# A change to a kernel

A Trainium2 kernel in raw Bass. Each change is traced through the code before it is run; then its result is given, and at the end why.

## The inputs

From the reference program:

~~~python
kernel_name = 'mk_gps_d1_gnn_r8_794c06'
~~~

The reference program's inputs, by name, type and shape:

~~~text
x: float32 [6250, 256]
src: int32 [100000]
dst: int32 [100000]
edge_attr_16: float32 [100000, 16]
edge_attr_4: float32 [100000, 4]
L0_gnn_W_n: float32 [256, 256]
L0_gnn_attn_l: float32 [8, 32, 4]
L0_gnn_attn_r: float32 [8, 32, 4]
L0_gnn_attn_m: float32 [8, 16, 4]
L0_mix_w_qkv: float32 [1536, 256]
L0_mix_w_out: float32 [256, 512]
L0_mix_b_out: float32 [256]
L0_ffn_router_w: float32 [8, 256]
L0_ffn_w1: float32 [8, 682, 256]
L0_ffn_w2: float32 [8, 256, 682]
L0_ffn_w3: float32 [8, 682, 256]
~~~

## The kernel

This version passes the check below. Parts that the changes do not touch are left out, as marked.

~~~python
from contextlib import ExitStack
import numpy as np
import concourse.bass as bass
from concourse import mybir
P = 128
F32 = mybir.dt.float32
I32 = mybir.dt.int32
ALU = mybir.AluOpType
ACT = mybir.ActivationFunctionType
AX = mybir.AxisListType
ds = bass.ds
NODES, DIM = 6250, 256
EDGES, EPRO, TYPES = 100000, 16, 4
GHEADS, GDIM = 8, 32
MHEADS, MDIM = 8, 64
INNER = MHEADS * MDIM
# ... lines 17 to 20 left out
NT = 2 * -(-NODES // (2 * P))
NP = NT * P
KC = DIM // P
ET = 7
GROUP = ET * P
NG = 4 * -(-EDGES // (4 * GROUP))
# ... lines 27 to 29 left out
NWIN = NT - 1
HT = GHEADS * TYPES
ROW = DIM + HT
AGG = DIM + GHEADS
HC = 6
HW = -(-HID // HC)
HP = HC * HW
SENT = DIM + 2
BLK = 2 * P
CAP = NP + BLK
NBLK = 2 * -(-((2 * NODES + EXPERTS * (BLK - 1)) // BLK) // 2)
TRASH = float(1 << 20)
def build(nc, x, src, dst, dst_first, dst_last, dst_head, dst_tail, dst_before, dst_after, dst_cols, mask, epro,
          w_n, w_nT, attn_lr, attn_m, w_kvT, w_q, w_oT, b_out, router, w1T, w3T, w2T, out):
    xnT_d = nc.dram_tensor("xn_transposed", [NT, P, KC * P], F32).ap()
    table = nc.dram_tensor("node_table", [NP, ROW], F32).ap()
    er_table = nc.dram_tensor("right_scores", [NP, HT], F32).ap()
    pens_d = nc.dram_tensor("chain_penalties", [NG + 2, 4 * P], F32).ap()
    agg_d = nc.dram_tensor("aggregate", [2 * NP, AGG], F32)
    with ExitStack() as ctx:
        ident = ctx.enter_context(nc.sbuf_tensor("ident", [P, P], F32))
        iota_row = ctx.enter_context(nc.sbuf_tensor("iota_row", [P, P], F32))
        iota_col = ctx.enter_context(nc.sbuf_tensor("iota_col", [P, 1], F32))
        zeros = ctx.enter_context(nc.sbuf_tensor("zeros", [P, 512], F32))
# ... lines 54 to 69 stand in the diff
def tools(nc, ctx, tag):
    def sb(name, shape, dt=F32):
        return ctx.enter_context(nc.sbuf_tensor(f"{tag}_{name}", shape, dt))
    def ps(name):
        return ctx.enter_context(nc.psum_tensor(f"{tag}_{name}", [P, 512], F32))
    taken = []
    ctx.callback(lambda: (nc.clear_and_free_semaphores(taken), nc.all_engine_barrier()))
    def sem(name):
        taken.append(nc.alloc_semaphore(f"{tag}_{name}"))
        return taken[-1]
    passed = sem("passed")
    def hold(eng):
        eng.sem_inc(passed, 1)
    def sems(name, n=2):
        return [sem(f"{name}{j}") for j in range(n)]
    return sb, ps, sem, sems, hold
def constants(nc, ident, iota_row, iota_col, zeros, eps_col):
    with ExitStack() as ctx:
        sb, ps, sem, sems, hold = tools(nc, ctx, "const")
        row_i, col_i = sb("row_i", [P, P], I32), sb("col_i", [P, 1], I32)
        blank, counted = sem("blank"), sem("counted")
        block = ctx.enter_context(nc.Block())
        @block.gpsimd
        def _(pool):
            pool.memset(zeros[:, :], 0.0)
            pool.memset(eps_col[:, :], EPS)
            pool.memset(ident[:, :], 0.0).then_inc(blank, 1)
            pool.iota(row_i[:, :], [[1, P]], base=0, channel_multiplier=0).then_inc(counted, 1)
            pool.iota(col_i[:, :], [[1, 1]], base=0, channel_multiplier=1).then_inc(counted, 1)
            pool.wait_ge(blank, 1)
            pool.affine_select(out=ident[:, :], in_=ident[:, :], compare_op=ALU.not_equal, fill=1.0,
                               base=0, pattern=[[-1, P]], channel_multiplier=1)
        @block.vector
        def _(dve):
# ... lines 104 to 143 stand in the diff
                    pool.wait_ge(xT_ok[b], i + 1)
                    pool.dma_start(xnT_d[ds(t, 1), :, :].rearrange("o p n -> (o p) n"),
                                   xT[:, b, :, :].rearrange("p k n -> p (k n)")).then_inc(stored[b], 16)
                    pool.wait_ge(proj_ok[b], i + 1)
# ... lines 148 to 249 stand in the diff
            dve.tensor_scalar(wmean[:, :], wmean[:, :], 1.0 / MDIM, None, ALU.mult).then_inc(centre, 1)
# ... lines 251 to 274 stand in the diff
            pd = pdots[:, :].rearrange("p (q n) -> p q n", q=PAIRS)
            for h in range(2):
                s = slice(h * MDIM, (h + 1) * MDIM)
# ... lines 278 to 306 stand in the diff
                for q in range(PAIRS):
# ... lines 308 to 339 stand in the diff
          ident, iota_row, iota_col, zeros, table, er_table, pens_d, agg_d):
    GA = NG + 2
    H, TT = GHEADS, TYPES
    with ExitStack() as ctx:
        sb, ps, sem, sems, hold = tools(nc, ctx, "edge")
        src_all, dst_i, dstf = sb("src_all", [P, NG, ET], I32), sb("dst_i", [P, NG, ET], I32), sb("dstf", [P, NG, ET])
        mask_all = sb("mask_all", [P, NG, ET, TT])
        first_i, last_i = sb("first_i", [P, GA], I32), sb("last_i", [P, GA], I32)
        first_f, wcol, span, last_ind = sb("first_f", [P, GA]), sb("wcol", [P, GA]), sb("span", [P, GA]), sb("last_ind", [P, GA])
        rel = sb("rel", [P, NG, ET])
        widest_f, widest = sb("widest_f", [P, 1]), sb("widest", [P, 1], I32)
        pen_prev, pen_next, pen_head, pen_tail = (sb(n, [P, GA, ET]) for n in ("pprev", "pnext", "phead", "ptail"))
        chain_i, chain_f = sb("chain_i", [GA, 4, P], I32), sb("chain_f", [GA, 4, P])
        chain_eq, chain_pen = sb("chain_eq", [GA, 3, P]), sb("chain_pen", [GA, 4, P])
        e0 = sb("e0", [1, P])
        wneg, one, gap = sb("wneg", [P, GA]), sb("one", [P, 1]), sb("gap", [WINDOW, 2, GROUP])
        dstb, oht, oh = sb("dstb", [P, 2, GROUP], I32), sb("oht", [P, 2, GROUP]), sb("oh", [P, 2, ET, P])
        erw, pens = sb("erw", [P, 2, HT]), sb("pens", [H, 2, 4, P])
# ... lines 358 to 360 left out
        z, e, f1, b1, m, m2, q = (sb(n, [P, 2, w]) for n, w in (("z", ET * HT), ("e", H * ET), ("f1", H * ET), ("b1", H * ET),
# ... lines 362 to 364 left out
        fd, fac, cs = sb("fd", [1, 2, H]), sb("fac", [1, 2, H]), sb("cs", [1, 2, AGG])
        osum = sb("osum", [P, 2, AGG])
        pR, pA, pO, pC = [ps("R0"), ps("R1")], [ps("A0"), ps("A1")], [ps("O0"), ps("O1")], ps("C")
        pB = ps("B")
        indices_in, chain_in, small_in = sem("indices_in"), sem("chain_in"), sem("small_in")
        pre, chained, pens_stored = sem("pre"), sem("chained"), sem("pens_stored")
        ready = sem("ready")
        cols_in, feats_in, pens_in, oht_ok, oh_ok, r_done, z_ok, zm_ok, s_ok, e_ok, f_ok, b_ok, m_ok, tails_up = (
            sems(n) for n in ("cols_in", "feats_in", "pens_in", "oht", "oh", "r_done", "z", "zm", "s", "e", "f", "b", "m", "tails_up"))
        seed_ok, rscan_ok, lscan_ok, c_ok, d_ok, cd_up, uc_ok, ud_ok, m2_ok, m3_ok, q_ok, fd_ok, fac_ok, cs_ok = (
            sems(n) for n in ("seed", "rscan", "lscan", "c", "d", "cd_up", "uc", "ud", "m2", "m3", "q", "fd", "fac", "cs"))
        gap_ok = sems("gap")
        penx_ok, osum_ok, stored, carry_up = (sems(n) for n in ("penx", "osum", "stored", "carry_up"))
        idx_ok, gathered, p_ok, msg_ok, out_done = (sems(n, NBUF) for n in ("idx", "gathered", "p", "msg", "out_done"))
# ... lines 379 to 384 left out
        def wait_sums_of_two_before(eng, i, b):
            eng.wait_ge(out_done[(b + 2) % 4], i + b // 2)
        narrow = ExitStack()
        block = narrow.enter_context(nc.Block())
        @block.sync
        def _(sp):
            sp.dma_start(src_all[:, :, :], src).then_inc(indices_in, 16)
            sp.dma_start(dst_i[:, :, :], dst).then_inc(indices_in, 16)
            sp.dma_start(first_i[:, :], dst_first.to_broadcast([P, GA])).then_inc(indices_in, 16)
            sp.dma_start(last_i[:, :], dst_last.to_broadcast([P, GA])).then_inc(indices_in, 16)
# ... lines 395 to 402 left out
            def load(g, c, u):
                w = sp.value_load(dst_first[0:1, ds(g, 1)], min_val=0, max_val=NP - P)
                sp.wait_ge(oht_ok[c], u)
                hold(sp)
                sp.dma_start(dstb[:, c, :], dst_cols[ds(g, 1), :].to_broadcast([P, GROUP])).then_inc(cols_in[c], 16)
                sp.wait_ge(r_done[c], u)
                hold(sp)
                sp.dma_start(oht[WINDOW:P, c, :], epro[:, ds(g * GROUP, GROUP)]).then_inc(feats_in[c], 16)
                sp.dma_start(erw[0:WINDOW, c, :], er_table[ds(w, WINDOW), :]).then_inc(feats_in[c], 16)
                sp.wait_ge(c_ok[c], u)
                sp.wait_ge(d_ok[c], u)
                hold(sp)
                sp.dma_start(pens[:, c, :, :], pens_d[ds(g, 1), :].rearrange("g (k p) -> g k p", k=4)
                             .to_broadcast([H, 4, P])).then_inc(pens_in[c], 16)
            def store(g, c, u):
                w = sp.value_load(dst_first[0:1, ds(g, 1)], min_val=0, max_val=NP - P)
                sp.wait_ge(osum_ok[c], u + 1)
                hold(sp)
                sp.wait_ge(stored[1 - c], 16 * (u + c))
                hold(sp)
                sp.dma_start(agg_d[ds(w, P), :], osum[:, c, :]).then_inc(stored[c], 16)
            load(0, 0, 0)
            load(1, 1, 0)
            @turns(sp, NG // 4)
            def _(i):
                for b in range(4):
                    g, c, u = 4 * i + b, b % 2, 2 * i + b // 2
                    if not (is_first(i) and b < 2):
                        store(g - 2, c, u - 1)
                    load(g + 2, c, u + 1)
            for c in range(2):
                store(NG - 2 + c, c, NG // 2 - 1)
            for c in range(2):
                sp.wait_ge(stored[c], 16 * (NG // 2))
# ... lines 437 to 440 left out
        def _(pool):
            pool.wait_ge(indices_in, 64)
            @turns(pool, NG // 4)
            def _(i):
                for b in range(4):
                    g = 4 * i + b
                    pool.wait_ge(out_done[b], i)
                    pool.tensor_copy(idx[:, b, :], src_all[:, ds(g, 1), :].rearrange("p o t -> p (o t)")).then_inc(idx_ok[b], 1)
                    pool.wait_ge(idx_ok[b], i + 1)
                    hold(pool)
                    for t in range(ET):
                        pool.indirect_dma_start(G[:, b, t, :], None, table, bass.IndirectOffsetOnAxis(idx[:, b, t:t + 1], 0)
                                                ).then_inc(gathered[b], 16)
        @block.vector
        def _(dve):
# ... lines 456 to 465 left out
            then(dve.tensor_tensor(span[:, :], span[:, :], first_f[:, :], ALU.subtract))
            then(dve.tensor_reduce(widest_f[:, :], span[:, :], AX.X, ALU.max))
# ... lines 468 to 470 left out
            then(dve.tensor_scalar(wneg[:, :], wcol[:, :], -1.0, None, ALU.mult))
            then(dve.memset(one[:, :], 1.0))
            then(dve.tensor_tensor(rel[:, :, :], dstf[:, :, :], first_f[:, 0:NG].rearrange("p (g o) -> p g o", o=1)
                                   .to_broadcast([P, NG, ET]), ALU.subtract))
# ... lines 475 to 478 left out
            then(dve.tensor_tensor(pen_head[:, 0:NG, :], dstf[:, :, :], dstf[:, :, 0:1].to_broadcast([P, NG, ET]), ALU.is_equal))
# ... lines 480 to 496 left out
            def step(i, b, front, back):
# ... lines 498 to 502 left out
                if front:
                    dve.wait_ge(gathered[b], 16 * ET * (i + 1))
                    dve.wait_ge(r_done[c], u + 1)
                    dve.tensor_tensor(z[:, c, :].rearrange("p (t n) -> p t n", t=ET), G[:, b, :, DIM:ROW],
                                      pR[c][:, 0:ET * HT].rearrange("p (t n) -> p t n", t=ET), ALU.add).then_inc(z_ok[c], 1)
# ... lines 508 to 513 left out
                if front:
                    mk = mask_all[:, ds(g, 1), :, :].rearrange("p o t (h y) -> p (o t) h y", h=1).to_broadcast([P, ET, H, TT])
                    dve.wait_ge(z_ok[c], u + 1)
                    dve.tensor_tensor(z4, z4, mk, ALU.mult).then_inc(zm_ok[c], 1)
                if back:
                    dve.wait_ge(uc_ok[cp], up + 1)
                    dve.wait_ge(m_ok[cp], up + 1)
                    dve.tensor_tensor(m2[:, cp, :], m[:, cp, :], uc[:, cp, :], ALU.max).then_inc(m2_ok[cp], 1)
                if front:
                    dve.wait_ge(zm_ok[c], u + 1)
                    dve.tensor_reduce(e[:, c, :].rearrange("p (h t) -> p t h", h=H), z4, AX.X, ALU.add).then_inc(s_ok[c], 1)
# ... lines 525 to 528 left out
                if front:
                    dve.wait_ge(s_ok[c], u + 1)
                    dve.scalar_tensor_tensor(e[:, c, :], e[:, c, :], SLOPE, e[:, c, :], ALU.mult, ALU.max).then_inc(e_ok[c], 1)
                if back:
                    dve.wait_ge(m3_ok[cp], up + 1)
                    dve.tensor_tensor(q[:, cp, :], e[:, cp, :], m3[:, cp, :], ALU.subtract).then_inc(q_ok[cp], 1)
                    dve.tensor_tensor(fd[:, cp, :], pB[0:1, cp * 2 * H:cp * 2 * H + H], m_ht[4][0:1, :, 0], ALU.subtract).then_inc(fd_ok[cp], 1)
                if front:
# ... lines 537 to 541 left out
                    dve.tensor_tensor(m[:, c, :], f1[:, c, :], b1[:, c, :], ALU.max).then_inc(m_ok[c], 1)
                if back:
                    g4 = G[:, bp, :, 0:DIM].rearrange("p t (h d) -> p t h d", h=H)
                    dve.wait_ge(p_ok[bp], ip + 1)
                    dve.tensor_tensor(g4, g4, G[:, bp, :, DIM:AGG].rearrange("p t (h o) -> p t h o", o=1)
                                      .to_broadcast([P, ET, H, GDIM]), ALU.mult).then_inc(msg_ok[bp], 1)
# ... lines 548 to 569 left out
                if back:
# ... lines 571 to 574 left out
                    dve.tensor_tensor(cs[:, cp, 0:DIM].rearrange("p (h d) -> p h d", h=H), pC[0:1, 0:DIM].rearrange("p (h d) -> p h d", h=H),
                                      fac[:, cp, :].rearrange("p (h o) -> p h o", o=1).to_broadcast([1, H, GDIM]), ALU.mult).then_inc(cs_ok[cp], 1)
                    dve.tensor_tensor(cs[:, cp, DIM:AGG], pC[0:1, DIM:AGG], fac[:, cp, :], ALU.mult).then_inc(cs_ok[cp], 1)
            @turns(dve, NG // 4)
            def _(i):
                for b in range(4):
                    step(i, b, True, not (is_first(i) and b == 0))
            step(NG // 4, 0, False, True)
        @block.scalar
        def _(act):
            act.wait_ge(ready, 1)
            def one_hot_nodes(i, b):
                g, c, u = place(i, b)
                act.wait_ge(cols_in[c], 16 * u + 16)
                act.activation(gap[:, c, :], dstb[0:WINDOW, c, :], ACT.Abs, bias=wneg[0:WINDOW, ds(g, 1)]).then_inc(gap_ok[c], 1)
                act.wait_ge(gap_ok[c], u + 1)
                act.wait_ge(r_done[c], u)
                act.activation(oht[0:WINDOW, c, :], gap[:, c, :], ACT.Relu, bias=one[0:WINDOW, 0:1], scale=-1.0).then_inc(oht_ok[c], 1)
# ... lines 593 to 626 left out
            def _(i):
                for b in range(4):
                    step(i, b, True, not (is_first(i) and b < 1), not (is_first(i) and b < 2))
# ... lines 630 to 632 left out
        def _(pe):
            pe.wait_ge(ready, 1)
            pe.wait_ge(small_in, 48)
            def scores(i, b):
# ... lines 637 to 640 left out
                for t in range(ET):
                    last = pe.matmul(pR[c][:, t * HT:(t + 1) * HT], oht[:, c, t * P:(t + 1) * P], erw[:, c, :], start=True, stop=True)
# ... lines 643 to 690 left out
            def _(i):
                for b in range(4):
                    step(i, b, True, not (is_first(i) and b < 1), not (is_first(i) and b < 2))
# ... lines 694 to 699 left out
def edges_of_wide_groups(nc, widest, src_all, dst_i, dst_first, rel, span, mask_all, edge_pens, e0, features, erw, pens,
# ... lines 701 to 703 left out
    with ExitStack() as ctx:
        sb, ps, sem, sems, hold = tools(nc, ctx, "wide")
# ... lines 706 to 713 left out
        cleared, loaded, gathered, indexed, edge_scores, spread = (
            sem(n) for n in ("cleared", "loaded", "gathered", "indexed", "edge_scores", "spread"))
        scored, scanned, tails_up, chain_scanned, turned, turned_back, shifted, scaled, weighted, fac_ok, fd_ok = (
            sem(n) for n in ("scored", "scanned", "tails_up", "chain_scanned", "turned", "turned_back", "shifted", "scaled",
                             "weighted", "fac", "fd"))
        messages, carried_ok, oh_ok, moved, summed, kept_ok, last_up, stored, osum_ok = (
            sem(n) for n in ("messages", "carried", "oh", "moved", "summed", "kept", "last_up", "stored", "osum"))
        block = ctx.enter_context(nc.Block())
# ... lines 722 to 904 left out
def feed_forward(nc, x, xnT_d, agg_d, mix, b_out, router, w1T, w3T, w2T, ident, eps_col, zeros, out):
    E = EXPERTS
# ... lines 907 to 914 left out
def combine(nc, x, xnT_d, agg_d, mix, b_out, router, ident, eps_col, x2_d, sent_d, counts):
    E = EXPERTS
    with ExitStack() as ctx:
        sb, ps, sem, sems, hold = tools(nc, ctx, "comb")
        xt, ag, xT = sb("x", [P, 2, DIM]), sb("agg", [P, 2, AGG]), sb("xT", [P, 2, KC * P])
        bias, rw, iota8 = sb("bias", [P, DIM]), sb("rw", [P, KC, E]), sb("iota8", [P, E])
# ... lines 921 to 923 left out
        stats, mv, sd, rs = sb("stats", [P, 2, 6]), sb("mv", [P, 2, 2]), sb("sd", [P, 2]), sb("rs", [P, 2])
        xn, xT2 = sb("xn", [P, 2, DIM]), sb("xT2", [P, 2, KC * P])
# ... lines 926 to 929 left out
        pm, pT, pl = [ps("m0"), ps("m1")], [ps("T0"), ps("T1")], [ps("l0"), ps("l1")]
        const_in, counted, iota_ok = sem("const_in"), sem("counted"), sem("iota_ok")
        tile_in, mixed, turned, xT2_ok, routed, stored, sd_ok, x2_ok, xn_ok, mv_ok, pr_ok, nm_ok, lg_ok = (
# ... lines 933 to 942 left out
        block = ctx.enter_context(nc.Block())
        @block.sync
        def _(sp):
            sp.dma_start(bias[:, :], b_out.to_broadcast([P, DIM])).then_inc(const_in, 16)
            sp.dma_start(rw[:, :, :], router.rearrange("(k p) e -> p k e", p=P)).then_inc(const_in, 16)
            @turns(sp, NT // 2)
            def _(i):
                for b in range(2):
                    t = 2 * i + b
                    sp.wait_ge(x2_ok[b], i)
                    hold(sp)
                    sp.dma_start(xt[:, b, :], x[ds(t * P, P), :]).then_inc(tile_in[b], 16)
                    sp.dma_start(ag[:, b, :], agg_d[ds(t * P, P), :]).then_inc(tile_in[b], 16)
                    sp.dma_start(xT[:, b, :], xnT_d[ds(t, 1), :, :].rearrange("o p n -> (o p) n")).then_inc(tile_in[b], 16)
# ... lines 957 to 967 left out
            def _(i):
                for b in range(2):
                    t = 2 * i + b
                    pool.wait_ge(x2_ok[b], i + 1)
                    pool.dma_start(x2_d[ds(t * P, P), :], x2[:, b, :]).then_inc(stored[b], 16)
                    pool.wait_ge(slot_ok[b], i + 1)
                    pool.wait_ge(rows_ok[b], 3 * i + 3)
                    hold(pool)
                    for k in range(2):
                        pool.indirect_dma_start(sent_d, bass.IndirectOffsetOnAxis(slot_i[:, b, k:k + 1], 0), rows[:, b, k, :], None,
                                                bounds_check=E * CAP - 1, oob_is_err=False).then_inc(sent[b], 16)
# ... lines 979 to 1060 left out
        def _(act):
            @turns(act, NT // 2)
            def _(i):
                for b in range(2):
                    act.wait_ge(mv_ok[b], i + 1)
                    act.activation(sd[:, b:b + 1], mv[:, b, 1:2], ACT.Sqrt, bias=eps_col[:, 0:1]).then_inc(sd_ok[b], 1)
                    act.wait_ge(turned[b], i + 1)
                    act.wait_ge(stored[b], 16 * i)
                    act.activation(xT2[:, b, :], pT[b][:, 0:KC * P], ACT.Copy).then_inc(xT2_ok[b], 1)
                    act.wait_ge(sent[b], 32 * i)
                    act.activation(rows[:, b, :, 0:DIM], xn[:, b, :].rearrange("p (o n) -> p o n", o=1).to_broadcast([P, 2, DIM]),
                                   ACT.Copy).then_inc(rows_ok[b], 1)
                    act.wait_ge(nm_ok[b], i + 1)
                    act.activation(pr[:, b, :], lg[:, b, :], ACT.Exp, bias=nm[:, b:b + 1]).then_inc(pr_ok[b], 1)
        @block.tensor
        def _(pe):
# ... lines 1077 to 1079 left out
            def _(i):
                for b in range(2):
                    pe.wait_ge(tile_in[b], 48 * i + 48)
                    pe.wait_ge(x2_ok[b], i)
                    for k in range(KC):
                        last = pe.matmul(pm[b][:, 0:DIM], xT[:, b, k * P:(k + 1) * P], mix[:, k, :], start=(k == 0), stop=(k == KC - 1))
# ... lines 1086 to 1088 left out
                    for k in range(KC):
                        last = pe.transpose(pT[b][:, k * P:(k + 1) * P], xn[:, b, k * P:(k + 1) * P], ident[:, :])
# ... lines 1091 to 1093 left out
                    for k in range(KC):
                        last = pe.matmul(pl[b][:, 0:E], xT2[:, b, k * P:(k + 1) * P], rw[:, k, :], start=(k == 0), stop=(k == KC - 1))
# ... lines 1096 to 1100 left out
def experts(nc, sent_d, counts, w1T, w3T, w2T, ident, zeros, y_d):
    E, TB = EXPERTS, BLK // P
    with ExitStack() as ctx:
        sb, ps, sem, sems, hold = tools(nc, ctx, "ffn")
        w1, w3, w2 = sb("w1", [P, 2, KC, HP]), sb("w3", [P, 2, KC, HP]), sb("w2", [HW, 2, HC, DIM])
        xr, xT, y = sb("xr", [P, 2, TB, SENT]), sb("xT", [P, 2, KC, BLK]), sb("y", [P, 2, TB, DIM])
# ... lines 1107 to 1115 left out
        ph1, ph3, py, pT = [ps("h1a"), ps("h1b")], [ps("h3a"), ps("h3b")], [ps("ya"), ps("yb")], [ps("Ta"), ps("Tb")]
        counted, own, table_ok, filled = sem("counted"), sem("own"), sem("table_ok"), sem("filled")
        w_in, x_in, turned, xT_ok, y_up, y_ok, stored = (sems(n) for n in ("w_in", "x_in", "turned", "xT", "y_up", "y", "stored"))
# ... lines 1119 to 1121 left out
        block = ctx.enter_context(nc.Block())
        @block.gpsimd
        def _(pool):
            pool.iota(cap_i[:, :], [[CAP, E]], base=0, channel_multiplier=0).then_inc(counted, 1)
            pool.iota(step_i[:, :], [[BLK, J]], base=0, channel_multiplier=0).then_inc(counted, 1)
            pool.iota(blk_i[:, :], [[1, NBLK]], base=0, channel_multiplier=0).then_inc(counted, 1)
            pool.iota(filler[:, :, DIM:DIM + 1].bitcast(I32), [[0, TB], [0, 1]], base=2 * NP, channel_multiplier=0).then_inc(counted, 1)
            @turns(pool, NBLK // 2)
            def _(i):
                for b in range(2):
                    pool.wait_ge(y_ok[b], TB * i + TB)
                    hold(pool)
                    for tt in range(TB):
                        pool.indirect_dma_start(y_d, bass.IndirectOffsetOnAxis(xr[:, b, tt, DIM:DIM + 1].bitcast(I32), 0),
                                                y[:, b, tt, :], None, bounds_check=2 * NODES - 1, oob_is_err=False).then_inc(stored[b], 16)
            for b in range(2):
                pool.wait_ge(stored[b], 16 * TB * (NBLK // 2))
# ... lines 1139 to 1211 left out
        def _(act):
            def transposed(i, b):
                act.wait_ge(turned[b], i + 1)
                act.activation(xT[:, b, :, :].rearrange("p k n -> p (k n)"), pT[b][:, :], ACT.Copy).then_inc(xT_ok[b], 1)
            @turns(act, NBLK // 2)
            def _(i):
                for b in range(2):
                    transposed(i, b)
                    for g in range(3):
                        q = (3 * b + g) % 2
                        nq = 3 * i + (3 * b + g) // 2
                        act.wait_ge(h_up[q], nq + 1)
                        act.activation(s1[:, q, :, :].rearrange("p c n -> p (c n)"), ph1[q][0:HW, :], ACT.Silu).then_inc(s_ok[q], 1)
        @block.tensor
        def _(pe):
            def transposes(i, b):
                pe.wait_ge(x_in[b], 16 * i + 16)
                pe.wait_ge(xT_ok[b], i)
                for k in range(KC):
                    for tt in range(TB):
                        last = pe.transpose(pT[b][:, k * BLK + tt * P:k * BLK + (tt + 1) * P], xr[:, b, tt, k * P:(k + 1) * P], ident[:, :])
                last.then_inc(turned[b], 1)
            def hidden(i, b, g):
                q = (3 * b + g) % 2
                for w, p in ((w1, ph1), (w3, ph3)):
                    for m in range(2):
                        for k in range(KC):
                            c0 = (2 * g + m) * HW
                            last = pe.matmul(p[q][0:HW, m * BLK:(m + 1) * BLK], w[:, b, k, c0:c0 + HW], xT[:, b, k, :],
                                             start=(k == 0), stop=(k == KC - 1))
                last.then_inc(h_up[q], 1)
            def outputs(s, b, g):
                pe.wait_ge(h_ok[g], s + 1)
                for tt in range(TB):
                    for m in range(2):
                        last = pe.matmul(py[tt][:, 0:DIM], h[:, g, m, tt * P:(tt + 1) * P], w2[:, b, 2 * g + m, :],
# ... lines 1248 to 1270 left out
def finish(nc, x2_d, y_d, out):
    W = 4
    whole = NODES // (W * P)
    spans = [(r, min(P, NODES - r)) for r in range(whole * W * P, NODES, P)]
    with ExitStack() as ctx:
        sb, ps, sem, sems, hold = tools(nc, ctx, "fin")
        xt, yt, ys = sb("x", [P, 2, W, DIM]), sb("y", [P, 2, W, 2, DIM]), sb("ys", [P, 2, W, DIM])
        tile_in, sum_ok, done, stored = (sems(n) for n in ("tile_in", "sum", "done", "stored"))
        block = ctx.enter_context(nc.Block())
        steps = [(j * W * P, W, P) for j in range(whole)] + [(r, 1, n) for r, n in spans]
        @block.sync
        def _(sp):
            for j, (r, w, n) in enumerate(steps):
                b = j % 2
                sp.wait_ge(stored[b], 16 * (j // 2))
                sp.dma_start(xt[0:n, b, 0:w, :], x2_d[r:r + w * n, :].rearrange("(p w) d -> p w d", w=w)).then_inc(tile_in[b], 16)
                sp.dma_start(yt[0:n, b, 0:w, :, :], y_d[2 * r:2 * (r + w * n), :].rearrange("(p w k) d -> p w k d", w=w, k=2)).then_inc(tile_in[b], 16)
        @block.vector
        def _(dve):
            for j, (r, w, n) in enumerate(steps):
                b = j % 2
                dve.wait_ge(tile_in[b], 32 * (j // 2) + 32)
                dve.wait_ge(stored[b], 16 * (j // 2))
                dve.tensor_tensor(ys[0:n, b, 0:w, :], yt[0:n, b, 0:w, 0, :], yt[0:n, b, 0:w, 1, :], ALU.add).then_inc(sum_ok[b], 1)
                dve.wait_ge(sum_ok[b], j // 2 + 1)
                dve.tensor_tensor(ys[0:n, b, 0:w, :], ys[0:n, b, 0:w, :], xt[0:n, b, 0:w, :], ALU.add).then_inc(done[b], 1)
        @block.scalar
        def _(act):
            for j, (r, w, n) in enumerate(steps):
                b = j % 2
                act.wait_ge(done[b], j // 2 + 1)
                act.dma_start(out[r:r + w * n, :].rearrange("(p w) d -> p w d", w=w), ys[0:n, b, 0:w, :]).then_inc(stored[b], 16)
            for b in range(2):
                act.wait_ge(stored[b], 16 * ((len(steps) + 1 - b) // 2))
# ... lines 1305 to 1314 left out
    before = np.concatenate([np.full(1, -1, dst.dtype), tail[:-1]])
    after = np.concatenate([head[1:], np.full(1, -1, dst.dtype)])
    chain = [rows(v.reshape(NG, P), NG + 2) for v in (head, tail, before, after)]
    first, last = rows(grouped[:, 0, 0], NG + 2)[None], rows(grouped[:, -1, -1], NG + 2)[None]
# ... lines 1319 to 1322 left out
    lr = np.zeros((GHEADS, GDIM, 2, GHEADS, TYPES), np.float32)
# ... lines 1324 to 1338 left out
        attn_lr=lr.reshape(DIM, 2 * HT), attn_m=attn_m, w_kvT=w_qkv[INNER:].T, w_q=w_qkv[:INNER],
        w_oT=a["L0_mix_w_out"].T, b_out=a["L0_mix_b_out"][None], router=a["L0_ffn_router_w"].T,
# ... lines 1341 to 1348 left out
~~~

## The check

Each version is built for the chip and then run in the instruction-level simulator with its race detector on. The run must end, and the outputs must be finite and agree with the reference within bounds. A version can fail by a data race, a semaphore race, a deadlock, NaN or inf, wrong values, a read of memory that it has not written, or a refusal by the build. The simulator fills memory that was never written with NaN and refuses most reads of bytes that still belong to an earlier tile.

## Change 1, to the kernel above

~~~diff
--- before.py
+++ after.py
@@ -54,16 +54,17 @@
         eps_col = ctx.enter_context(nc.sbuf_tensor("eps_col", [P, 1], F32))
         mix = ctx.enter_context(nc.sbuf_tensor("mix_matrix", [P, KC, DIM], F32))
         constants(nc, ident, iota_row, iota_col, zeros, eps_col)
-        project_nodes(nc, x, w_n, w_nT, attn_lr, ident, eps_col, zeros, xnT_d, table, er_table, agg_d)
-        mix_matrix(nc, xnT_d, w_kvT, w_q, w_oT, zeros, eps_col, mix)
+        project_and_mix(nc, x, w_n, w_nT, attn_lr, w_kvT, w_q, w_oT, ident, eps_col, zeros, xnT_d, table, er_table, agg_d, mix)
         edges(nc, src, dst, dst_first, dst_last, dst_head, dst_tail, dst_before, dst_after, dst_cols, mask, epro,
               attn_m, ident, iota_row, iota_col, zeros, table, er_table, pens_d, agg_d)
         feed_forward(nc, x, xnT_d, agg_d, mix, b_out, router, w1T, w3T, w2T, ident, eps_col, zeros, out)
-def turns(eng, count):
+def turns(eng, count, last=False):
     def run(body):
         body(0)
-        with eng.Fori(1, count) as i:
+        with eng.Fori(1, count - last) as i:
             body(i)
+        if last:
+            body(count - 1)
     return run
 def is_first(i):
     return isinstance(i, int) and i == 0
@@ -104,40 +105,64 @@
             dve.wait_ge(counted, 2)
             dve.tensor_copy(iota_row[:, :], row_i[:, :])
             dve.tensor_copy(iota_col[:, :], col_i[:, :])
-def project_nodes(nc, x, w_n, w_nT, attn_lr, ident, eps_col, zeros, xnT_d, table, er_table, agg_d):
+def project_and_mix(nc, x, w_n, w_nT, attn_lr, w_kvT, w_q, w_oT, ident, eps_col, zeros, xnT_d, table, er_table, agg_d, mix):
     WID = DIM + 2 * HT
+    KV = 2 * INNER
+    PAIRS = INNER // P
+    GROUPS = KV // MDIM
+    TURNS = NT // 2
     with ExitStack() as ctx:
         sb, ps, sem, sems, hold = tools(nc, ctx, "proj")
         wn_T, lr = sb("wnT", [P, KC, DIM]), sb("lr", [P, KC, 2 * HT])
         wcat = sb("wcat", [P, KC, WID])
+        wkv, wmean = sb("wkv", [P, KC, KV]), sb("wmean", [P, KC * GROUPS])
+        wq, wo = sb("wq", [P, PAIRS, DIM]), sb("wo", [P, PAIRS, DIM])
         xt, xn = sb("x", [P, 2, DIM]), sb("xn", [P, 2, DIM])
         stats, mv = sb("stats", [P, 2, 6]), sb("mv", [P, 2, 2])
         sd, rs = sb("sd", [P, 2]), sb("rs", [P, 2])
         xT, proj = sb("xT", [P, 2, KC, P]), sb("proj", [P, 2, WID])
-        pT, pP = [ps("T0"), ps("T1")], [ps("P0"), ps("P1")]
-        weights_in, scores_folded, wcat_ready = sem("weights_in"), sem("scores_folded"), sem("wcat_ready")
+        sq, var, kv_sd = sb("sq", [P, 2, KV]), sb("var", [P, 2, GROUPS]), sb("kv_sd", [P, 2, GROUPS])
+        sdp, rr = sb("sdp", [P, 2, MHEADS]), sb("rr", [P, 2, MHEADS])
+        kn, vc = sb("kn", [P, 2, INNER]), sb("vc", [P, 2, INNER])
+        dT, t1 = sb("dotsT", [P, PAIRS, P]), sb("t1", [P, PAIRS, DIM])
+        pT, pP, pdots = ps("T"), [ps("P0"), ps("P1")], ps("dots")
+        pkv = [[ps("k0"), ps("v0")], [ps("k1"), ps("v1")]]
+        weights_in, scores_folded, wcat_ready, centre, centred, cleared = (
+            sem(n) for n in ("weights_in", "scores_folded", "wcat_ready", "centre", "centred", "cleared"))
         x_in, stats_ok, mv_ok, sd_ok, rs_ok, xn_ok, turned, xT_ok, projected, proj_ok, stored = (
             sems(n) for n in ("x_in", "stats", "mv", "sd", "rs", "xn", "turned", "xT", "projected", "proj_ok", "stored"))
-        cleared = sem("cleared")
+        kv_ok, sq_ok, var_ok, kv_sd_ok, sdp_ok, rr_ok, kn_ok, vc_ok, dots_ok = (
+            sems(n) for n in ("kv", "sq", "var", "kv_sd", "sdp", "rr", "kn", "vc", "dots"))
+        dots_done, dT_zero, dT_ok, t1_done, t1_ok, m_done, m_ok = (
+            sem(n) for n in ("dots_done", "dT_zero", "dT_ok", "t1_done", "t1_ok", "m_done", "m_ok"))
+        def other(i, b, d):
+            return i + (b + d) // 2, (b + d) % 2
+        def exists(i, b, d):
+            return not isinstance(i, int) or 0 <= 2 * i + b + d < NT
         block = ctx.enter_context(nc.Block())
         @block.sync
         def _(sp):
+            def load(i, b):
+                sp.wait_ge(xn_ok[b], i)
+                hold(sp)
+                sp.dma_start(xt[:, b, :], x[ds((2 * i + b) * P, P), :]).then_inc(x_in[b], 16)
+            load(0, 0)
+            load(0, 1)
             sp.dma_start(wn_T[:, :, :], w_nT.rearrange("(k p) n -> p k n", p=P)).then_inc(weights_in, 16)
             sp.dma_start(lr[:, :, :], attn_lr.rearrange("(k p) n -> p k n", p=P)).then_inc(weights_in, 16)
             sp.dma_start(wcat[:, :, 0:DIM], w_n.rearrange("(k p) n -> p k n", p=P)).then_inc(weights_in, 16)
-            for t in range(NT):
-                sp.dma_start(agg_d[t * P:(t + 1) * P, :], zeros[:, 0:AGG]).then_inc(cleared, 16)
-            @turns(sp, NT // 2)
-            def _(i):
-                for b in range(2):
-                    t = 2 * i + b
-                    sp.wait_ge(xn_ok[b], i)
-                    hold(sp)
-                    sp.dma_start(xt[:, b, :], x[ds(t * P, P), :]).then_inc(x_in[b], 16)
-            sp.wait_ge(cleared, 16 * NT)
+            sp.dma_start(wkv[:, :, :], w_kvT.rearrange("(k p) n -> p k n", p=P)).then_inc(weights_in, 16)
+            sp.dma_start(wq[:, :, :], w_q.rearrange("(k p) n -> p k n", p=P)).then_inc(weights_in, 16)
+            sp.dma_start(wo[:, :, :], w_oT.rearrange("(k p) n -> p k n", p=P)).then_inc(weights_in, 16)
+            sp.dma_start(agg_d[0:NP, :].rearrange("(t p) n -> p t n", p=P), zeros[:, 0:AGG].rearrange("p (o n) -> p o n", o=1)
+                         .to_broadcast([P, NT, AGG])).then_inc(cleared, 16)
+            with sp.Fori(1, TURNS) as i:
+                for b in range(2):
+                    load(i, b)
+            sp.wait_ge(cleared, 16)
         @block.gpsimd
         def _(pool):
-            @turns(pool, NT // 2)
+            @turns(pool, TURNS)
             def _(i):
                 for b in range(2):
                     t = 2 * i + b
@@ -148,102 +173,50 @@
                     pool.dma_start(table[ds(t * P, P), :], proj[:, b, 0:ROW]).then_inc(stored[b], 16)
                     pool.dma_start(er_table[ds(t * P, P), :], proj[:, b, ROW:WID]).then_inc(stored[b], 16)
             for b in range(2):
-                pool.wait_ge(stored[b], 48 * (NT // 2))
+                pool.wait_ge(stored[b], 48 * TURNS)
         @block.vector
         def _(dve):
+            def moments(i, b):
+                dve.wait_ge(x_in[b], 16 * i + 16)
+                dve.bn_stats(stats[:, b, :], xt[:, b, :]).then_inc(stats_ok[b], 1)
+                dve.wait_ge(stats_ok[b], i + 1)
+                hold(dve)
+                dve.bn_aggr(mv[:, b, :], stats[:, b, :]).then_inc(mv_ok[b], 1)
+            def normalise(i, b):
+                dve.wait_ge(sd_ok[b], i + 1)
+                dve.reciprocal(rs[:, b:b + 1], sd[:, b:b + 1]).then_inc(rs_ok[b], 1)
+                dve.wait_ge(rs_ok[b], i + 1)
+                dve.wait_ge(turned[b], i)
+                dve.tensor_scalar(xn[:, b, :], xt[:, b, :], mv[:, b, 0:1], rs[:, b:b + 1],
+                                  ALU.subtract, ALU.mult).then_inc(xn_ok[b], 1)
+            def variances(i, b):
+                dve.wait_ge(sq_ok[b], 2 * i + 2)
+                dve.tensor_reduce(var[:, b, :], sq[:, b, :].rearrange("p (g d) -> p g d", d=MDIM), AX.X,
+                                  ALU.add).then_inc(var_ok[b], 1)
+            def scale_keys(i, b):
+                dve.wait_ge(kv_sd_ok[b], i + 1)
+                dve.tensor_tensor(sdp[:, b, :], kv_sd[:, b, 0:MHEADS], kv_sd[:, b, MHEADS:GROUPS],
+                                  ALU.mult).then_inc(sdp_ok[b], 1)
+                dve.wait_ge(sdp_ok[b], i + 1)
+                dve.reciprocal(rr[:, b, :], sdp[:, b, :]).then_inc(rr_ok[b], 1)
+                dve.wait_ge(rr_ok[b], i + 1)
+                dve.wait_ge(dots_ok[b], i)
+                dve.tensor_tensor(kn[:, b, :].rearrange("p (g d) -> p g d", d=MDIM),
+                                  pkv[b][0][:, :].rearrange("p (g d) -> p g d", d=MDIM),
+                                  rr[:, b, :].rearrange("p (g o) -> p g o", o=1).to_broadcast([P, MHEADS, MDIM]),
+                                  ALU.mult).then_inc(kn_ok[b], 1)
+            def keep_projection(i, b):
+                dve.wait_ge(projected[b], i + 1)
+                dve.wait_ge(stored[b], 48 * i)
+                dve.tensor_copy(proj[:, b, :], pP[b][:, 0:WID]).then_inc(proj_ok[b], 1)
+            moments(0, 0)
+            normalise(0, 0)
+            moments(0, 1)
+            normalise(0, 1)
             dve.wait_ge(scores_folded, 1)
             for k in range(KC):
                 dve.tensor_copy(wcat[:, k, DIM:WID], pP[0][:, k * 2 * HT:(k + 1) * 2 * HT]).then_inc(wcat_ready, 1)
-            @turns(dve, NT // 2)
-            def _(i):
-                for b in range(2):
-                    t = 2 * i + b
-                    dve.wait_ge(x_in[b], 16 * i + 16)
-                    dve.bn_stats(stats[:, b, :], xt[:, b, :]).then_inc(stats_ok[b], 1)
-                    dve.wait_ge(stats_ok[b], i + 1)
-                    hold(dve)
-                    dve.bn_aggr(mv[:, b, :], stats[:, b, :]).then_inc(mv_ok[b], 1)
-                    dve.wait_ge(sd_ok[b], i + 1)
-                    dve.reciprocal(rs[:, b:b + 1], sd[:, b:b + 1]).then_inc(rs_ok[b], 1)
-                    dve.wait_ge(rs_ok[b], i + 1)
-                    dve.wait_ge(turned[b], i)
-                    dve.tensor_scalar(xn[:, b, :], xt[:, b, :], mv[:, b, 0:1], rs[:, b:b + 1],
-                                      ALU.subtract, ALU.mult).then_inc(xn_ok[b], 1)
-                    dve.wait_ge(projected[b], i + 1)
-                    dve.wait_ge(stored[b], 48 * i)
-                    dve.tensor_copy(proj[:, b, :], pP[b][:, 0:WID]).then_inc(proj_ok[b], 1)
-        @block.scalar
-        def _(act):
-            @turns(act, NT // 2)
-            def _(i):
-                for b in range(2):
-                    t = 2 * i + b
-                    act.wait_ge(mv_ok[b], i + 1)
-                    act.activation(sd[:, b:b + 1], mv[:, b, 1:2], ACT.Sqrt, bias=eps_col[:, 0:1]).then_inc(sd_ok[b], 1)
-                    act.wait_ge(turned[b], i + 1)
-                    act.wait_ge(stored[b], 48 * i)
-                    act.activation(xT[:, b, :, :].rearrange("p k n -> p (k n)"), pT[b][:, 0:KC * P],
-                                   ACT.Copy).then_inc(xT_ok[b], 1)
-        @block.tensor
-        def _(pe):
-            pe.wait_ge(weights_in, 48)
-            for m in range(KC):
-                for k in range(KC):
-                    last = pe.matmul(pP[0][:, m * 2 * HT:(m + 1) * 2 * HT], wn_T[:, k, m * P:(m + 1) * P],
-                                     lr[:, k, :], start=(k == 0), stop=(k == KC - 1))
-            last.then_inc(scores_folded, 1)
-            pe.wait_ge(wcat_ready, KC)
-            @turns(pe, NT // 2)
-            def _(i):
-                for b in range(2):
-                    t = 2 * i + b
-                    pe.wait_ge(xn_ok[b], i + 1)
-                    pe.wait_ge(xT_ok[b], i)
-                    for k in range(KC):
-                        last = pe.transpose(pT[b][:, k * P:(k + 1) * P], xn[:, b, k * P:(k + 1) * P], ident[:, :])
-                    last.then_inc(turned[b], 1)
-                    pe.wait_ge(xT_ok[b], i + 1)
-                    pe.wait_ge(proj_ok[b], i)
-                    for k in range(KC):
-                        last = pe.matmul(pP[b][:, 0:WID], xT[:, b, k, :], wcat[:, k, :],
-                                         start=(k == 0), stop=(k == KC - 1))
-                    last.then_inc(projected[b], 1)
-def mix_matrix(nc, xnT_d, w_kvT, w_q, w_oT, zeros, eps_col, mix):
-    KV = 2 * INNER
-    PAIRS = INNER // P
-    GROUPS = KV // MDIM
-    with ExitStack() as ctx:
-        sb, ps, sem, sems, hold = tools(nc, ctx, "mix")
-        wkv, wmean = sb("wkv", [P, KC, KV]), sb("wmean", [P, KC * GROUPS])
-        wq, wo = sb("wq", [P, PAIRS, DIM]), sb("wo", [P, PAIRS, DIM])
-        xT = sb("xT", [P, 2, KC * P])
-        sq, var, sd = sb("sq", [P, 2, KV]), sb("var", [P, 2, GROUPS]), sb("sd", [P, 2, GROUPS])
-        sdp, rr = sb("sdp", [P, 2, MHEADS]), sb("rr", [P, 2, MHEADS])
-        kn, vc = sb("kn", [P, 2, INNER]), sb("vc", [P, 2, INNER])
-        dT, t1 = sb("dotsT", [P, PAIRS, P]), sb("t1", [P, PAIRS, DIM])
-        pkv = [[ps("k0"), ps("v0")], [ps("k1"), ps("v1")]]
-        pdots, pm = ps("dots"), [ps("m0"), ps("m1")]
-        weights_in, centre, centred = sem("weights_in"), sem("centre"), sem("centred")
-        xT_in, kv_ok, sq_ok, var_ok, sd_ok, sdp_ok, rr_ok, kn_ok, vc_ok, dots_ok = (
-            sems(n) for n in ("xT_in", "kv", "sq", "var", "sd", "sdp", "rr", "kn", "vc", "dots"))
-        dots_done, dT_zero, dT_ok, t1_done, t1_ok, m_done, m_ok = (
-            sem(n) for n in ("dots_done", "dT_zero", "dT_ok", "t1_done", "t1_ok", "m_done", "m_ok"))
-        block = ctx.enter_context(nc.Block())
-        @block.sync
-        def _(sp):
-            sp.dma_start(wkv[:, :, :], w_kvT.rearrange("(k p) n -> p k n", p=P)).then_inc(weights_in, 16)
-            sp.dma_start(wq[:, :, :], w_q.rearrange("(k p) n -> p k n", p=P)).then_inc(weights_in, 16)
-            sp.dma_start(wo[:, :, :], w_oT.rearrange("(k p) n -> p k n", p=P)).then_inc(weights_in, 16)
-            @turns(sp, NT // 2)
-            def _(i):
-                for b in range(2):
-                    t = 2 * i + b
-                    sp.wait_ge(kv_ok[b], i)
-                    hold(sp)
-                    sp.dma_start(xT[:, b, :], xnT_d[ds(t, 1), :, :].rearrange("o p n -> (o p) n")).then_inc(xT_in[b], 16)
-        @block.vector
-        def _(dve):
-            dve.wait_ge(weights_in, 48)
+            dve.wait_ge(weights_in, 96)
             w3 = wkv[:, :, :].rearrange("p k (g d) -> p (k g) d", d=MDIM)
             dve.tensor_reduce(wmean[:, :], w3, AX.X, ALU.add).then_inc(centre, 1)
             dve.wait_ge(centre, 1)
@@ -251,24 +224,20 @@
             dve.wait_ge(centre, 2)
             dve.tensor_tensor(w3, w3, wmean[:, :].rearrange("p (g o) -> p g o", o=1).to_broadcast([P, KC * GROUPS, MDIM]),
                               ALU.subtract).then_inc(centred, 1)
-            @turns(dve, NT // 2)
-            def _(i):
-                for b in range(2):
-                    t = 2 * i + b
-                    dve.wait_ge(sq_ok[b], 2 * i + 2)
-                    dve.tensor_reduce(var[:, b, :], sq[:, b, :].rearrange("p (g d) -> p g d", d=MDIM), AX.X,
-                                      ALU.add).then_inc(var_ok[b], 1)
-                    dve.wait_ge(sd_ok[b], i + 1)
-                    dve.tensor_tensor(sdp[:, b, :], sd[:, b, 0:MHEADS], sd[:, b, MHEADS:GROUPS],
-                                      ALU.mult).then_inc(sdp_ok[b], 1)
-                    dve.wait_ge(sdp_ok[b], i + 1)
-                    dve.reciprocal(rr[:, b, :], sdp[:, b, :]).then_inc(rr_ok[b], 1)
-                    dve.wait_ge(rr_ok[b], i + 1)
-                    dve.wait_ge(dots_ok[b], i)
-                    dve.tensor_tensor(kn[:, b, :].rearrange("p (g d) -> p g d", d=MDIM),
-                                      pkv[b][0][:, :].rearrange("p (g d) -> p g d", d=MDIM),
-                                      rr[:, b, :].rearrange("p (g o) -> p g o", o=1).to_broadcast([P, MHEADS, MDIM]),
-                                      ALU.mult).then_inc(kn_ok[b], 1)
+            @turns(dve, TURNS, last=True)
+            def _(i):
+                for b in range(2):
+                    if exists(i, b, -1):
+                        variances(*other(i, b, -1))
+                    if exists(i, b, 2):
+                        moments(*other(i, b, 2))
+                    if exists(i, b, -1):
+                        scale_keys(*other(i, b, -1))
+                    if exists(i, b, 2):
+                        normalise(*other(i, b, 2))
+                    keep_projection(i, b)
+            variances(TURNS - 1, 1)
+            scale_keys(TURNS - 1, 1)
             dve.memset(dT[:, :, :], 0.0).then_inc(dT_zero, 1)
             dve.wait_ge(dT_zero, 1)
             dve.wait_ge(dots_done, 1)
@@ -278,29 +247,73 @@
                 dve.tensor_copy(dT[s, :, s], pd[s, :, s]).then_inc(dT_ok, 1)
             for q in range(PAIRS):
                 dve.wait_ge(t1_done, q + 1)
-                dve.tensor_copy(t1[:, q, :], pm[q % 2][:, 0:DIM]).then_inc(t1_ok, 1)
+                dve.tensor_copy(t1[:, q, :], pP[q % 2][:, 0:DIM]).then_inc(t1_ok, 1)
             for c in range(KC):
                 dve.wait_ge(m_done, c + 1)
-                dve.tensor_scalar(mix[:, c, :], pm[c][:, 0:DIM], 1.0 / NODES, None, ALU.mult).then_inc(m_ok, 1)
+                dve.tensor_scalar(mix[:, c, :], pP[c][:, 0:DIM], 1.0 / NODES, None, ALU.mult).then_inc(m_ok, 1)
         @block.scalar
         def _(act):
-            @turns(act, NT // 2)
-            def _(i):
-                for b in range(2):
-                    t = 2 * i + b
-                    act.wait_ge(kv_ok[b], i + 1)
-                    act.wait_ge(var_ok[b], i)
-                    for h in range(2):
-                        act.activation(sq[:, b, h * INNER:(h + 1) * INNER], pkv[b][h][:, :], ACT.Square).then_inc(sq_ok[b], 1)
-                    act.wait_ge(dots_ok[b], i)
-                    act.activation(vc[:, b, :], pkv[b][1][:, :], ACT.Copy).then_inc(vc_ok[b], 1)
-                    act.wait_ge(var_ok[b], i + 1)
-                    act.activation(sd[:, b, :], var[:, b, :], ACT.Sqrt, bias=eps_col[:, 0:1],
-                                   scale=1.0 / MDIM).then_inc(sd_ok[b], 1)
+            def deviation(i, b):
+                act.wait_ge(mv_ok[b], i + 1)
+                act.activation(sd[:, b:b + 1], mv[:, b, 1:2], ACT.Sqrt, bias=eps_col[:, 0:1]).then_inc(sd_ok[b], 1)
+            def keep_turned(i, b):
+                act.wait_ge(turned[b], i + 1)
+                act.wait_ge(stored[b], 48 * i)
+                act.wait_ge(kv_ok[b], i)
+                act.activation(xT[:, b, :, :].rearrange("p k n -> p (k n)"), pT[:, b * KC * P:(b + 1) * KC * P],
+                               ACT.Copy).then_inc(xT_ok[b], 1)
+            def squares(i, b):
+                act.wait_ge(kv_ok[b], i + 1)
+                act.wait_ge(var_ok[b], i)
+                for h in range(2):
+                    act.activation(sq[:, b, h * INNER:(h + 1) * INNER], pkv[b][h][:, :], ACT.Square).then_inc(sq_ok[b], 1)
+            def keep_values(i, b):
+                act.wait_ge(dots_ok[b], i)
+                act.activation(vc[:, b, :], pkv[b][1][:, :], ACT.Copy).then_inc(vc_ok[b], 1)
+            def key_deviations(i, b):
+                act.wait_ge(var_ok[b], i + 1)
+                act.activation(kv_sd[:, b, :], var[:, b, :], ACT.Sqrt, bias=eps_col[:, 0:1],
+                               scale=1.0 / MDIM).then_inc(kv_sd_ok[b], 1)
+            deviation(0, 0)
+            deviation(0, 1)
+            keep_turned(0, 0)
+            @turns(act, TURNS, last=True)
+            def _(i):
+                for b in range(2):
+                    if exists(i, b, -1):
+                        squares(*other(i, b, -1))
+                    if exists(i, b, 1):
+                        keep_turned(*other(i, b, 1))
+                    if exists(i, b, -1):
+                        keep_values(*other(i, b, -1))
+                        key_deviations(*other(i, b, -1))
+                    if exists(i, b, 2):
+                        deviation(*other(i, b, 2))
+            squares(TURNS - 1, 1)
+            keep_values(TURNS - 1, 1)
+            key_deviations(TURNS - 1, 1)
         @block.tensor
         def _(pe):
-            pe.wait_ge(centred, 1)
-            pe.matmul(pdots[:, :], zeros[:, 0:P], zeros[:, :], start=True, stop=False, skip_group_check=True)
+            def turn_nodes(i, b):
+                pe.wait_ge(xn_ok[b], i + 1)
+                pe.wait_ge(xT_ok[1 - b], i + b)
+                for k in range(KC):
+                    last = pe.transpose(pT[:, (b * KC + k) * P:(b * KC + k + 1) * P], xn[:, b, k * P:(k + 1) * P], ident[:, :])
+                last.then_inc(turned[b], 1)
+            def project(i, b):
+                pe.wait_ge(xT_ok[b], i + 1)
+                pe.wait_ge(proj_ok[b], i)
+                for k in range(KC):
+                    last = pe.matmul(pP[b][:, 0:WID], xT[:, b, k, :], wcat[:, k, :], start=(k == 0), stop=(k == KC - 1))
+                last.then_inc(projected[b], 1)
+            def keys_and_values(i, b):
+                pe.wait_ge(kn_ok[b], i)
+                pe.wait_ge(vc_ok[b], i)
+                for h in range(2):
+                    for k in range(KC):
+                        last = pe.matmul(pkv[b][h][:, :], xT[:, b, k, :], wkv[:, k, h * INNER:(h + 1) * INNER],
+                                         start=(k == 0), stop=(k == KC - 1))
+                last.then_inc(kv_ok[b], 1)
             def dots(i, b):
                 pe.wait_ge(kn_ok[b], i + 1)
                 pe.wait_ge(vc_ok[b], i + 1)
@@ -308,32 +321,39 @@
                     last = pe.matmul(pdots[:, q * P:(q + 1) * P], vc[:, b, q * P:(q + 1) * P],
                                      kn[:, b, q * P:(q + 1) * P], start=False, stop=False, skip_group_check=True)
                 last.then_inc(dots_ok[b], 1)
-                return last
-            @turns(pe, NT // 2)
-            def _(i):
-                for b in range(2):
-                    t = 2 * i + b
-                    pe.wait_ge(xT_in[b], 16 * i + 16)
-                    pe.wait_ge(kn_ok[b], i)
-                    pe.wait_ge(vc_ok[b], i)
-                    for h in range(2):
-                        for k in range(KC):
-                            last = pe.matmul(pkv[b][h][:, :], xT[:, b, k * P:(k + 1) * P],
-                                             wkv[:, k, h * INNER:(h + 1) * INNER], start=(k == 0), stop=(k == KC - 1))
-                    last.then_inc(kv_ok[b], 1)
-                for b in range(2):
-                    dots(i, b)
+            pe.wait_ge(weights_in, 96)
+            for m in range(KC):
+                for k in range(KC):
+                    last = pe.matmul(pP[0][:, m * 2 * HT:(m + 1) * 2 * HT], wn_T[:, k, m * P:(m + 1) * P],
+                                     lr[:, k, :], start=(k == 0), stop=(k == KC - 1))
+            last.then_inc(scores_folded, 1)
+            pe.matmul(pdots[:, :], zeros[:, 0:P], zeros[:, :], start=True, stop=False, skip_group_check=True)
+            turn_nodes(0, 0)
+            pe.wait_ge(wcat_ready, KC)
+            pe.wait_ge(centred, 1)
+            @turns(pe, TURNS, last=True)
+            def _(i):
+                for b in range(2):
+                    if exists(i, b, 1):
+                        turn_nodes(*other(i, b, 1))
+                    project(i, b)
+                    keys_and_values(i, b)
+                    if exists(i, b, -1):
+                        dots(*other(i, b, -1))
+            dots(TURNS - 1, 1)
             pe.matmul(pdots[:, :], zeros[:, 0:P], zeros[:, :], start=False, stop=True,
                       skip_group_check=True).then_inc(dots_done, 1)
             pe.wait_ge(dT_ok, 2)
+            pe.wait_ge(proj_ok[0], TURNS)
+            pe.wait_ge(proj_ok[1], TURNS)
             for q in range(PAIRS):
                 if q >= 2:
                     pe.wait_ge(t1_ok, q - 1)
-                pe.matmul(pm[q % 2][:, 0:DIM], dT[:, q, :], wo[:, q, :], start=True, stop=True).then_inc(t1_done, 1)
+                pe.matmul(pP[q % 2][:, 0:DIM], dT[:, q, :], wo[:, q, :], start=True, stop=True).then_inc(t1_done, 1)
             pe.wait_ge(t1_ok, PAIRS)
             for c in range(KC):
                 for q in range(PAIRS):
-                    last = pe.matmul(pm[c][:, 0:DIM], wq[:, q, c * P:(c + 1) * P], t1[:, q, :],
+                    last = pe.matmul(pP[c][:, 0:DIM], wq[:, q, c * P:(c + 1) * P], t1[:, q, :],
                                      start=(q == 0), stop=(q == PAIRS - 1))
                 last.then_inc(m_done, 1)
 def edges(nc, src, dst, dst_first, dst_last, dst_head, dst_tail, dst_before, dst_after, dst_cols, mask, epro, attn_m,
~~~

### Trace

1. The diff in order.
 - `build` calls `project_and_mix` in place of two functions.
 - `turns` gains `last`, which peels the final trip.
 - Buffers: the `mix` set moves into "proj", its `sd` becomes `kv_sd`, `pT` is one bank holding both halves, and `pm` becomes `pP`.
 - SP: six weight loads on `weights_in`, one broadcast DMA clearing `agg_d`, and a direct `Fori`. The `xnT_d` reload and `xT_in` are gone.
 - Pool: only the count's name changes.
 - DVE, ACT and PE: per-tile functions run at offsets -1, 0, +1 and +2. The tail uses `pP`.

2. Sizes. NODES 6250 gives NT = 50, TURNS = 25, NP = 6400. `turns(..., last=True)` runs body(0), i = 1..23, body(24). With n = 2i+b, `other(i,0,-1)` is (i-1,1), `other(i,1,-1)` is (i,0), `other(i,1,1)` is (i+1,0) and `other(i,b,2)` is (i+1,b). Inside `Fori` the largest n+2 is 47+2 = 49, which exists. In body(24), n = 48 has n+1 = 49 and no n+2; n = 49 has neither. At n = 0, -1 is refused. Tiles 0..49 are each visited once: tile 49's trailing stages come from the calls after the loop, tiles 0 and 1 lead from the prologue.

3. PSUM space: `pT` 1, `pP` 2, `pdots` 1, `pkv` 4, which is 8 banks of 2 KiB, exactly the memory. SBUF grows by merging two small sets, with `wkv` and `sq` at 8 KiB each the largest; nowhere near 208 KiB.

4. Does a PE transpose meet an ACT read in the shared `pT` bank? The Trainium skill's PSUM page makes any such overlap in one bank and quadrant an error, even at disjoint columns. `turn_nodes(i,b)` has `pe.wait_ge(xT_ok[1 - b], i + b)`. Tile 1: `xT_ok[0] >= 1`, tile 0's copy. Tile 2: `xT_ok[1] >= 1`, tile 1's copy. Tile 49: `xT_ok[0] >= 25`, tile 48's copy. The preceding reader of the whole bank is always finished, and ACT reads the new half only after `turned[b]`. Closed by that wait.

5. `xT[b]` now has three readers: `project`, `keys_and_values` and Pool's store. `keep_turned(i,b)` waits `stored[b] >= 48*i` and `kv_ok[b] >= i`. For tile 2 these are 48 and 1: three stores complete, and the last key/value matmul complete. `project` precedes it on PE, where matmuls complete in program order. All three readers are covered.

6. `pkv[b]`: ACT squares both banks and copies [1]; DVE reads [0] for `kn`. DVE's read follows `kv_sd_ok`, which follows `var_ok`, which follows both squares, so the two engines never share bank [0]. The next write, `keys_and_values(i,b)`, waits `kn_ok[b] >= i` and `vc_ok[b] >= i`. The work on tile n-1 and PE's work on tile n use different b.

7. `pP`: the fold fills `pP[0]`; DVE copies twice and PE waits `wcat_ready, KC` = 2 before `project(0,0)`. Later `proj_ok[b] >= i` guards each reuse. At the tail `proj_ok[0]` and `proj_ok[1]` are both waited at 25 before t1 uses the banks. For q = 2, `t1_ok >= 1`; q = 3, 2; then `t1_ok >= 4` before the final products.

8. `pdots`: one start=True zero matmul opens the bank; other PE starts go to other banks, so its bits survive. `dots` uses start=False and each of 50 tiles contributes once. `dots_done` comes from the closing matmul, after dots(24,1).

9. Small buffers. `xn`: `normalise(i,b)` waits `turned[b] >= i`. `xt`: load(i,b) waits `xn_ok[b] >= i`, after both its readers. `mv`: before `bn_aggr` rewrites it, DVE waited `sd_ok` for the previous tile, which covers ACT's read, and `x_in[b]`, whose load waited `xn_ok[b]`, which covers DVE's own read in `normalise`. `sd` is rewritten after `mv_ok` of tile n+2, later than DVE's reciprocal of tile n. `sq` is guarded by `var_ok[b] >= i`. `var` is rewritten after DVE saw the previous `kv_sd_ok`; `kn` and `vc` wait `dots_ok[b] >= i`. Same-engine results on DVE (`stats`, `rs`, `sdp`, `rr`) each have a wait before use; `mv` is covered through ACT's `sd_ok`.

10. Can the prologue stall? DVE: moments 0, normalise 0 (needs deviation 0), moments 1, normalise 1. ACT: deviation 0, deviation 1, keep_turned 0. PE: weights, fold, transpose 0, then `wcat_ready` and `centred`. ACT's deviation 1 waits for DVE, which needs only deviation 0. PE's transpose needs xn 0. DVE then folds and centres with no dependence on later PE work. No cycle.

11. Slot n in the steady state, say 10. PE transposes 11 first, needing xn 11 (DVE slot 9) and xT 10 (ACT slot 9). ACT squares 9, copies xT 11 with `stored` for tile 9 (projection kept in DVE slot 9) and `kv_ok` for 9, then vc 9, key deviation 9, deviation 12. DVE reduces 9 and issues moments 12 before waiting for ACT's key deviation 9; deviation 12 therefore has its input. PE projects 10, makes keys 10 (needs kn 8 and vc 8, slot 9), then dots 9, which waits only on slot-10 work of DVE and ACT. DVE ends with projection 10, available before dots 9. For the last slots, skipped calls are skipped alike on every engine. No circular wait.

12. Could a partial DMA count satisfy a wait? `weights_in` is waited only at 96 = 6×16, its total. `stored[b] >= 48*i`: the first store of round i requires `xT_ok[b] >= i+1`, whose producer already waited 48*i. DVE's same wait is behind `projected`, hence behind that chain. `cleared` is 16 for one DMA. None is ambiguous.

13. Clear DMA: destination `[P, 50, 264]` over rows t*128+p, source `zeros` with a zero step in the middle. The skill allows a source to repeat; every destination row is named once. 128 partitions over 16 engines give about 8×50 = 400 runs each, far under 65,535. All 6400 old rows are cleared, and `zeros` is 512 wide.

14. Values: `wkv` is centred before PE reads it, through `centred`. Layout `xT[:, b, k, :]` equals what was stored and reloaded. `kv_sd` keeps scale 1/MDIM and key/value halves 0:8 and 8:16. `xnT_d` is still written and drained at 1200 per semaphore for `combine`.

15. Forecast: no fault found. The riskiest new access is the transpose into the shared `pT` bank beside ACT's read, closed by `pe.wait_ge(xT_ok[1 - b], i + b)`; second is the `xT` rewrite, closed by `act.wait_ge(kv_ok[b], i)`. The version should pass.

Verdict before the run: it passes the check (chance of passing: 90 in 100).

### Result

The version passed the check.

## Why change 1 passed

A near version failed with a data race:

~~~text
PsumBankConflict: PSUM bank conflict (core 0): PE WRITE(proj_T) and the earlier Activation READ(proj_T) both use PSUM bank 0, partitions 0-31, and nothing orders them: the earlier instruction is Activation instruction #3 and engine PE is only synchronized with Activation instructions through #2.
Prior Instruction I-399 : ACT Activation wait:S[proj_kv0]>=0 out=[dt.float32@proj_xT_set:[[512, 128], [1, 256]]] in=[dt.float32@proj_T_set:[[512, 128], [1, 256]], 0, 1, 0] func=ActivationFunctionType.Copy  update:S[proj_xT0]++1
[cut]
~~~

From that version to this one:

~~~diff
--- before.py
+++ after.py
@@ -297,5 +297,5 @@
             def turn_nodes(i, b):
                 pe.wait_ge(xn_ok[b], i + 1)
-                pe.wait_ge(xT_ok[b], i)
+                pe.wait_ge(xT_ok[1 - b], i + b)
                 for k in range(KC):
                     last = pe.transpose(pT[:, (b * KC + k) * P:(b * KC + k + 1) * P], xn[:, b, k * P:(k + 1) * P], ident[:, :])
~~~

The easiest place to break is `pT`. It is now one PSUM bank whose two 256-column halves belong to the two buffers, and without a wait PE could transpose the next tile while ACT still copies the current one. `pe.wait_ge(xT_ok[1 - b], i + b)` makes each transpose wait for the copy of the tile just before it: tile 1 needs `xT_ok[0]` at 1, tile 2 needs `xT_ok[1]` at 1, and tile 49 needs `xT_ok[0]` at 25. ACT reads a half only after `turned[b]`.

The near version waited `xT_ok[b]` for `i`, which protects only the same half. For tile 1 that is `xT_ok[1] >= 0`, already met. The message names the ACT copy from columns 0 to 255 that increments `proj_xT0`, Activation instruction #3: it follows `deviation(0, 0)` and `deviation(0, 1)` and is `keep_turned(0, 0)`. The PE write is likely `turn_nodes(0, 1)`. `xn_ok[1]` reaches PE through the second deviation, which matches "through #2".

The message states the rule by bank and partitions. The PSUM skill page agrees: two engines in one bank and quadrant collide even at disjoint columns, and the chip does not arbitrate.

The trace in hindsight. The forecast was right, and step 4 decided it: it named the shared bank and recounted the wait for tiles 1, 2 and 49. The near version's message confirms that this wait carries the order. Steps 5 to 9 also hold on recount: `xT` by `stored` and `kv_ok`, `pkv` by `kn_ok` and `vc_ok`, `pP` by `proj_ok` at 25 and `t1_ok` at 1, 2 and 4. The pass settles, for the simulator, the doubts about a circular wait in steps 10 and 11 and the zero-step clear in step 13.

To carry over. When two double-buffer halves are packed into one PSUM bank and share a quadrant, check that each PE write is ordered after the other engine's latest read of either half, because a wait on the same half's semaphore can leave disjoint columns of that bank in collision, unless it also implies that read.
